# A change to a kernel

A Trainium2 kernel in raw Bass. Each change is traced through the code before it is run; then its result is given, and at the end why.

## The inputs

From the reference program:

~~~python
kernel_name = 'mk_gnn_preln_d1_gnn_r8_6da32f'
_drawn_inputs = setup_inputs
def setup_inputs(seed: int=0):
    np.random.seed(seed)
    _w = jnp.asarray
    def _rec_inputs():
        import jax
        import jax.numpy as jnp
        _gk = jax.random.key(seed)
        x = -0.0003713 + 1 * jax.random.normal(jax.random.fold_in(_gk, 1), (6250, 256), jnp.float32)
        _s = jax.random.randint(jax.random.fold_in(_gk, 2), (50000,), 0, 6250, jnp.int32)
        _d = jax.random.randint(jax.random.fold_in(_gk, 3), (50000,), 0, 6250, jnp.int32)
        _loop = jnp.arange(6250, dtype=jnp.int32)
        src = jnp.concatenate([_s, _d, _loop])
        dst = jnp.concatenate([_d, _s, _loop])
        _o = jnp.argsort(dst, stable=True)
        src = src[_o]
        dst = dst[_o]
        edge_attr_2 = -0.000414295 + 0.999828 * jax.random.normal(jax.random.fold_in(_gk, 12), (106250, 2), jnp.float32)
        node_vec1 = jax.random.uniform(jax.random.fold_in(_gk, 13), (6250, 1), jnp.float32, 0.0, 0.999957)
        return (x, src, dst, edge_attr_2, node_vec1)
    x, src, dst, edge_attr_2, node_vec1 = _rec_inputs()
    def _L0_gnn_setup():
        import jax, jax.numpy as jnp
        import numpy as np
        N_NODES = 6250
        N_EDGES = 100000
        D = 256
        EPS = 1e-08
        BN_EPS = 1e-05
        key = jax.random.key(seed)
        ks = jax.random.split(key, 11)
        return {'h': jax.random.normal(ks[0], (N_NODES, D), jnp.float32), 'eig': jax.random.normal(ks[1], (N_EDGES, 2), jnp.float32), 'snorm_n': jax.random.uniform(ks[2], (N_NODES, 1), jnp.float32), 'W1': jax.random.normal(ks[3], (2 * D, D), jnp.float32) * (1.0 / np.sqrt(2 * D)), 'b1': jnp.zeros((D,), jnp.float32), 'W2': jax.random.normal(ks[4], (4 * D, D), jnp.float32) * (1.0 / np.sqrt(4 * D)), 'b2': jnp.zeros((D,), jnp.float32), 'gamma': jnp.ones((D,), jnp.float32), 'beta': jnp.zeros((D,), jnp.float32), 'src': jax.random.randint(ks[5], (N_EDGES,), 0, N_NODES, jnp.int64 if jax.config.jax_enable_x64 else jnp.int32), 'dst': jax.random.randint(ks[6], (N_EDGES,), 0, N_NODES, jnp.int64 if jax.config.jax_enable_x64 else jnp.int32)}
    _L0_gnn_all = _L0_gnn_setup()
    _L0_gnn_in = {k: v for k, v in _L0_gnn_all.items() if k in ('W1', 'b1', 'W2', 'b2', 'gamma', 'beta')}
    del _L0_gnn_all
    return {'x': x, 'src': src, 'dst': dst, 'edge_attr_2': edge_attr_2, 'node_vec1': node_vec1, 'L0_gnn_W1': _L0_gnn_in['W1'], 'L0_gnn_b1': _L0_gnn_in['b1'], 'L0_gnn_W2': _L0_gnn_in['W2'], 'L0_gnn_b2': _L0_gnn_in['b2'], 'L0_gnn_gamma': _L0_gnn_in['gamma'], 'L0_gnn_beta': _L0_gnn_in['beta']}
def setup_inputs(seed=0):
    import zlib
    import numpy as np
    out = dict(_drawn_inputs(seed))
    spreads = {'L0_gnn_b1': (0.0, 0.292),
     'L0_gnn_b2': (0.0, 0.1),
     'L0_gnn_gamma': (1.0, 0.2),
     'L0_gnn_beta': (0.0, 0.1)}
    factors = {}
    for name, (base, spread) in spreads.items():
        noise = np.random.default_rng([zlib.crc32(name.encode()), seed]).standard_normal(out[name].shape)
        drawn = base * np.exp(spread * noise) if base else spread * noise
        out[name] = jnp.asarray(drawn.astype(out[name].dtype))
    for name, factor in factors.items():
        out[name] = (out[name] * factor).astype(out[name].dtype)
    return out
~~~

## The kernel

This version passes the check below. Parts that the changes do not touch are left out, as marked.

~~~python
from contextlib import ExitStack
import concourse.bass as bass
from concourse import mybir
F32 = mybir.dt.float32
I32 = mybir.dt.int32
U32 = mybir.dt.uint32
ALU = mybir.AluOpType
ACT = mybir.ActivationFunctionType
AX_X = mybir.AxisListType.X
P = 128
D = 256
HALVES = D // P
SUMS = 3
RUNS = 2
RUN_TILES = 2
TILES = RUNS * RUN_TILES
# ... lines 17 to 19 left out
RING = 3
GROUPS = 6
UNIT_RUNS = RING * RUNS
SUPER = 4
PARTS = HALVES + 1
# ... lines 25 to 30 stand in the diff
def build(nc, x, src, dst, eig, snorm, W1, b1, W2, b2, gamma, beta, out):
    N = x.shape[0]
    E = src.shape[0]
    tiles = -(-E // P)
    groups = -(-tiles // TILES)
    slots = groups * TILES
    all_runs = groups * RUNS
    periods, rest = divmod(groups, GROUPS)
    margin = -(-N // (groups // RING))
# ... lines 40 to 42 left out
    units = 2 * periods + 2
    per_period = GROUPS * TILES
    last_nb = N - (periods * NB - margin)
    segs = periods + 2
    seg_first = AHEAD - margin - NB
    full, tail_rows = divmod(N, P)
    supers = full // SUPER
    chunks = full + 1
# ... lines 51 to 53 left out
    assert full % SUPER == 0 and tail_rows and 0 < rest < GROUPS and periods % 2 == 0 and 0 < last_nb <= NB
    assert rows_in == full_rb + 1 and all_runs <= 512 and HALVES * NB <= 512 and margin <= P and seg_first <= 0
    assert segs % GEN_SEGS == 0 and 16 * GEN_SEGS * slots < 65536
    assert W - NB >= margin and margin + seg_first + NB > 0
    h_dram = nc.dram_tensor("h_rows", [N, D], F32).ap()
    init_dram = nc.dram_tensor("first_sums", [segs + 1, P, PLANES, NB], F32).ap()
    ctx = ExitStack()
    with ctx:
        def sb(name, shape, dt=F32):
            return ctx.enter_context(nc.sbuf_tensor(name, shape, dt))
# ... lines 64 to 67 left out
        xh = sb("xh", [P, chunks, D])
        y_t = sb("y_t", [P, HALVES, chunks * P])
        h_sb = y_t[:, :, :].rearrange("p h n -> p (h n)").rearrange("p (c n) -> p c n", n=D)
        acc = sb("acc", [P, 2, PLANES, W])
        ring = sb("ring", [P, RING * TILES, D + 1])
        grp = sb("grp", [P, D + 1])
        w1 = sb("w1", [P, 2 * HALVES, D])
        w2 = sb("w2", [P, 4 * HALVES, D])
        ident = sb("ident", [P, P])
        ones = sb("ones", [P, P])
        nodes_iota = sb("nodes_iota", [P, NB])
        small = sb("small", [P, 32])
        eps = small[:, 0:1]
# ... lines 81 to 92 left out
        edges_f = sb("edges_f", [P, 4, slots])
        edges_src = sb("edges_src", [P, slots], I32)
        idx = sb("idx", [P, 2, per_period], I32)
        sel = sb("sel", [P, 2, TILES, COLS])
        b_rows = sb("b_rows", [P, HALVES, NB])
        h_rows = sb("h_rows_sb", [P, 2, D])
        h_blk = sb("h_blk", [P, HALVES, NB])
        spread_b = sb("spread_b", [P, HALVES, NB])
        inv = sb("inv", [P, 2, NB])
        sn = sb("sn", [P, 2, NB])
        bn = sb("bn", [P, HALVES, periods + 1, 6])
        bases = sb("bases", [1, units, UNIT_RUNS], I32)
# ... lines 105 to 110 stand in the diff
        shift = sb("shift", [P, chunks])
        raw_n = rows_in * P
        raw = sb("raw", [P, 5, rows_in, P])
        raw_i = [raw[:, k].bitcast(I32) for k in (0, 1)]
        raw_f = [raw[:, k] for k in (2, 3, 4)]
        assert rows_in <= 4 * HALVES
        eig_sb = w2[:, 0:rows_in, :]
        thr = sb("thr", [P, all_runs], I32)
# ... lines 119 to 121 left out
        early_a = acc[:, 1, :, :].rearrange("p a n -> p (a n)")[:, 0:12 * (D + 1)].rearrange("p (t n) -> p t n", n=D + 1)
        early_b = flat[:, 0:16 * (D + 1)].rearrange("p (t n) -> p t n", n=D + 1)
        early_tiles = EARLY * TILES
        assert early_tiles == RING * TILES + 12 + 16
        e_mv = sb("e_mv", [P, early_tiles, 2])
        e_std = sb("e_std", [P, early_tiles])
        e_rstd = sb("e_rstd", [P, early_tiles])
        e_shift = sb("e_shift", [P, early_tiles])
        def early(t):
            if t < RING * TILES:
                return ring[:, t, :]
            if t < RING * TILES + 12:
                return early_a[:, t - RING * TILES, :]
            return early_b[:, t - RING * TILES - 12, :]
        first_in_slot = [g for k in range(RING) for g in range(EARLY, EARLY + RING) if g % RING == k]
        gen_sel = ring[:, 0:3, :].rearrange("p a n -> p (a n)")[:, 0:SUMS * NB].rearrange("p (v n) -> p v n", v=SUMS)
        gen_rows = ring[:, 4, 0:D]
# ... lines 139 to 143 left out
        group_ps = [bank[k][:, 0:D + 1] for k in (0, 1)]
# ... lines 145 to 165 left out
        acc_zeroed = sem("acc_zeroed")
        grp_consts = sem("grp_consts")
        ring_ones = sem("ring_ones")
# ... lines 169 to 171 left out
        x_loaded = sems("x_loaded", supers + 1)
# ... lines 173 to 176 left out
        h_ready = sem("h_ready")
        h_stored = sem("h_stored")
        xh_steps = sem("xh_steps")
# ... lines 180 to 184 left out
        gen_stored = sem("gen_stored")
        gen_loaded = sem("gen_loaded")
        idx_ready = sem("idx_ready")
        early_gathered = sems("early_gathered", EARLY)
        early_steps = sem("early_steps")
        early_var = sem("early_var")
        early_std = sem("early_std")
        early_inv = sem("early_inv")
        early_scale = sem("early_scale")
        early_ready = sem("early_ready")
        gathered = sems("gathered", RING)
# ... lines 196 to 200 left out
        added = sem("added")
# ... lines 202 to 223 left out
        y_turned = sem("y_turned")
        fin_ready = sem("fin_ready")
        out_stored = sem("out_stored")
        def super_of(s):
# ... lines 228 to 234 stand in the diff
            return isinstance(number, int) and number in values
        def block_of(j):
            if known(j, 0):
                return 0, margin, margin
            if known(j, periods):
# ... lines 240 to 254 stand in the diff
            period(periods, 0, rest)
            for p in range(rest, GROUPS):
                part(p, periods - 1, 1)
            for p in range(GROUPS):
                part(p, periods, 0)
        def carry_waits(engine):
            engine.sem_inc(waits_carried, 1)
        def fast(engine):
            engine.wait_ge(flag_ready, 1)
            return engine.value_load(flag[0:1, 0:1], min_val=0, max_val=1)
        block = ctx.enter_context(nc.Block())
        @block.sync
        def _(sp):
            def load_edges(a, to, loaded):
                sp.dma_start(to[:, 0:full_rb, :], a[0:full_rb * P * P].rearrange("(r t e) -> t r e", r=full_rb, t=P)
                             ).then_inc(loaded, 16)
            def load_edges_rest(a, to, loaded):
                sp.dma_start(to[0:rest_rows, full_rb, :],
                             a[full_rb * P * P:(full_rb * P + rest_rows) * P].rearrange("(t e) -> t e", e=P)
                             ).then_inc(loaded, 16)
                sp.dma_start(to[rest_rows:rest_rows + 1, full_rb, 0:tail_edges],
# ... lines 276 to 279 left out
            for s in range(supers + 1):
# ... lines 281 to 283 left out
                n, rows = super_of(s)
                sp.dma_start(xh[0:rows, super_chunks(s), :], super_rows(x, s)).then_inc(x_loaded[s], 16)
            sp.wait_ge(acc_zeroed, 1)
            sp.dma_start(init_dram[0], acc[:, 0, :, 0:NB]).then_inc(gen_stored, 16)
            for s in range(supers + 1):
                n, rows = super_of(s)
                sp.wait_ge(h_ready, s + 1)
                sp.dma_start(super_rows(h_dram, s), h_sb[0:rows, super_chunks(s), :]).then_inc(h_stored, 16)
            sp.wait_ge(h_stored, 16 * (supers + 1))
            sp.wait_ge(gen_stored, 16)
            with sp.If(fast(sp) == 0):
                with sp.Fori(0, segs) as m:
                    sp.wait_ge(gen_kept, m + 2)
                    carry_waits(sp)
                    sp.dma_start(init_dram[bass.ds(m + 1, 1), :, :, :].rearrange("a p s n -> p (a s) n"), gen_keep
                                 ).then_inc(gen_stored, 16)
                sp.wait_ge(gen_stored, 16 * (segs + 1))
                for m, to in ((0, AHEAD - NB), (1, AHEAD)):
                    sp.dma_start(acc[:, 0, :, to:to + NB], init_dram[m + 1]).then_inc(gen_loaded, 16)
            sp.nop()
            sp.wait_ge(tables_set, 1)
            for w, to in ((W1, w1), (W2, w2)):
                sp.dma_start(to[:, :, :], w.rearrange("(k p) n -> p k n", p=P)).then_inc(w_loaded, 16)
            def load_acc(m, b, to):
                at = sp.value_load(seg_at[0:1, m:m + 1] if isinstance(m, int) else seg_at[0:1, bass.ds(m, 1)],
                                   min_val=0, max_val=segs)
                sp.dma_start(acc[:, b, :, to:to + NB],
                             init_dram[bass.ds(at, 1), :, :, :].rearrange("a p s n -> p (a s) n")).then_inc(acc_loaded[b], 16)
            def load_rows(j, b):
                start, _, w = block_of(j)
                if not known(j, 0):
                    sp.wait_ge(h_turned, j)
                    carry_waits(sp)
                if w == NB:
                    sp.dma_start(h_rows[0:margin, :, :], h_dram[bass.ds(start, NB), :].rearrange("(c p) n -> p c n", c=2)
# ... lines 319 to 322 left out
                        sp.dma_start(h_rows[0:n, c, :], h_dram[start + c * margin:start + c * margin + n, :]
                                     ).then_inc(rows_loaded, 16)
                if not known(j, 0, 1):
                    sp.wait_ge(blk_done, j - 1)
# ... lines 327 to 333 stand in the diff
                        sp.wait_ge(passed, RING + GROUPS)
                        load_acc(2, 1, AHEAD)
                    elif not known(k, periods):
                        sp.wait_ge(acc_shifted, k)
                        carry_waits(sp)
                        load_acc(k + 2, 1 - b, AHEAD)
            edge_loop(sp, group, lambda p, j, b: None)
            for s in range(supers + 1):
                n, rows = super_of(s)
                sp.wait_ge(fin_ready, s + 1)
                sp.dma_start(super_rows(out, s), xh[0:rows, super_chunks(s), :]).then_inc(out_stored, 16)
            sp.wait_ge(out_stored, 16 * (supers + 1))
        @block.gpsimd
        def _(pool):
# ... lines 348 to 350 left out
            pool.memset(ident[:, :], 0.0).then_inc(consts, 1)
            pool.memset(ones[:, :], 1.0).then_inc(consts, 1)
            pool.memset(eps[:, :], NORM_EPS).then_inc(consts, 1)
            pool.wait_ge(consts, 3)
            pool.affine_select(out=ident[:, :], in_=ident[:, :], compare_op=ALU.not_equal, fill=1.0, base=0,
                               pattern=[[-1, P]], channel_multiplier=1).then_inc(consts, 1)
            pool.iota(nodes_iota[:, :].bitcast(I32), [[1, NB]], base=0, channel_multiplier=0).then_inc(consts, 1)
            paired = periods * GROUPS * RUNS
            pool.iota(thr[:, 0:paired], [[NB, periods], [0, GROUPS * RUNS]], base=-margin,
                      channel_multiplier=0).then_inc(thresholds, 1)
            pool.iota(thr[:, paired:all_runs], [[0, all_runs - paired]], base=periods * NB - margin,
                      channel_multiplier=0).then_inc(thresholds, 1)
            pool.iota(seg_gen[:, :], [[1, segs]], base=1, channel_multiplier=0).then_inc(thresholds, 1)
            pool.memset(ring[:, :, D], 1.0).then_inc(ring_ones, 1)
            pool.memset(early_a[:, :, D], 1.0).then_inc(early_ones, 1)
            pool.wait_ge(src_loaded, 16 * 3)
            pool.tensor_copy(raw_f[0], raw_i[0]).then_inc(edges_float, 1)
            def gather_early(g):
                for t in range(g * TILES, (g + 1) * TILES):
                    pool.indirect_dma_start(
                        out=early(t)[:, 0:D], out_offset=None, in_=x,
                        in_offset=bass.IndirectOffsetOnAxis(ap=edges_src[:, t:t + 1].bitcast(U32), axis=0),
                    ).then_inc(early_gathered[g], 16)
            pool.wait_ge(edges_copied, -(-rows_in // 4))
            for g in range(2 * RING):
# ... lines 376 to 385 left out
            pool.memset(early_b[:, :, D], 1.0).then_inc(early_ones, 1)
            for g in range(2 * RING, EARLY):
                gather_early(g)
            pool.wait_ge(h_stored, 16 * (supers + 1))
            with pool.If(fast(pool) == 0):
                for c in range(segs // GEN_SEGS):
                    with pool.Fori(0, GEN_SEGS * slots) as i:
# ... lines 393 to 396 left out
                        pool.indirect_dma_start(
                            out=gen_rows, out_offset=None, in_=h_dram,
                            in_offset=bass.IndirectOffsetOnAxis(ap=gen_idx.bitcast(U32), axis=0),
                        ).then_inc(gen_gathered[c], 16)
                pool.wait_ge(gen_kept, segs + 1)
# ... lines 402 to 409 stand in the diff
                if q == 0 or known(g, EARLY):
                    pool.wait_ge(idx_ready, k)
                pool.wait_ge(passed, g - EARLY + 2 + RING if known(g, EARLY, EARLY + 1) else 1 + RING if known(g, EARLY + 2) else g + 1)
                carry_waits(pool)
                for t in range(TILES):
                    pool.indirect_dma_start(
                        out=ring[:, q % RING * TILES + t, 0:D], out_offset=None, in_=h_dram,
                        in_offset=bass.IndirectOffsetOnAxis(
                            ap=idx[:, b, q * TILES + t:q * TILES + t + 1].bitcast(U32), axis=0),
                    ).then_inc(gathered[q % RING], 16)
            edge_loop(pool, group, lambda p, j, b: None)
        @block.tensor
        def _(pe):
            pe.wait_ge(consts, 5)
            fill = 0
            for a in range(3):
                pe.wait_ge(edges_float, a + 1)
                for first in range(0, rows_in, 4):
                    if fill >= 4:
                        pe.wait_ge(edges_copied, fill - 3)
                    for r in range(first, min(first + 4, rows_in)):
                        rows = min(P, slots - r * P)
                        last = pe.transpose(bank[fill % 4][:, (r - first) * P:(r - first) * P + rows],
                                            raw_f[a][0:rows, r, :], ident[0:rows, 0:rows])
# ... lines 434 to 441 left out
            with pe.If(fast(pe) == 0):
                pe.sem_inc(gen_summed, 1)
                def gen_tile(c, i, first, last):
# ... lines 445 to 447 left out
                    for h in range(HALVES):
                        rows = gen_rows[:, h * P:(h + 1) * P]
                        pe.matmul(bank[2 * h][:, 0:2 * NB], rows, gen_sel[:, 0:2, :].rearrange("p v n -> p (v n)"),
                                  start=first, stop=last, skip_group_check=True)
                        pe.matmul(bank[2 * h + 1][:, 0:NB], rows, gen_sel[:, 2, :], start=first, stop=last,
# ... lines 453 to 457 left out
                for c in range(segs // GEN_SEGS):
                    with pe.Fori(0, GEN_SEGS) as m:
                        pe.wait_ge(gen_kept, m + (c * GEN_SEGS + 1))
                        carry_waits(pe)
                        gen_tile(c, m * slots, True, False)
                        with pe.Fori(1, slots - 1) as t:
# ... lines 464 to 469 stand in the diff
                g = k * GROUPS + q
                if not known(g, 0, 1):
                    pe.wait_ge(grp_kept, g - 1)
                pe.wait_ge(sel_ready, g + 1)
                was_early = isinstance(g, int) and g < EARLY
                if was_early:
                    pe.wait_ge(early_ready, g + 1)
                    if g == RING:
                        pe.wait_ge(early_ones, 1)
                    if g == 2 * RING:
                        pe.wait_ge(early_ones, 2)
                else:
                    pe.wait_ge(gathered[q % RING], 16 * TILES * (2 * k + (q // RING + 1 - first_in_slot[q % RING] // RING)))
                for i in range(RUN_TILES):
                    for u in range(RUNS):
                        t = u * RUN_TILES + i
                        last = pe.matmul(group_ps[q % 2][u * COLS:(u + 1) * COLS, :], sel[:, q % 2, t, :],
                                         early(g * TILES + t) if was_early else ring[:, q % RING * TILES + t, :],
                                         start=(i == 0), stop=(i == RUN_TILES - 1), tile_position=(0, u * COLS), skip_group_check=True)
                last.then_inc(passed, 1)
            def turn_group(g, k):
                pe.wait_ge(grp_kept, g + 1)
                if not known(g, 0):
                    pe.wait_ge(added, RUNS * g - (RUNS - 1))
                to = turned_ps[k]
                for h in range(HALVES):
                    pe.transpose(to[:, h * P:(h + 1) * P], grp[:, h * P:(h + 1) * P], ident[:, :])
                pe.matmul(to[:, HALVES * P:PARTS * P], grp[:, D:D + 1].to_broadcast([P, P]), ident[:, :], start=True, stop=True,
                          skip_group_check=True).then_inc(grp_turned, 1)
            def dense(to, weights, c, of, w, start, stop):
                for ho in range(HALVES):
                    for h in range(HALVES):
                        last = pe.matmul(to[:, ho, 0:w], weights[:, c * HALVES + h, ho * P:(ho + 1) * P], of[:, h, :],
# ... lines 503 to 512 left out
            def product(p, j, b):
# ... lines 514 to 517 left out
                if p == 0:
                    if not known(j, 0):
                        pe.wait_ge(diff_ready, j)
                    pe.wait_ge(rows_loaded, 16 * (j + 1 + (w > margin and w < NB)))
                    for h in range(HALVES):
                        for c in range(-(-w // margin)):
                            n = min(margin, w - c * margin)
                            last = pe.transpose(feat_ps[:, h, c * margin:c * margin + n],
                                                h_rows[0:n, c, h * P:(h + 1) * P], ident[0:n, 0:n])
                    last.then_inc(h_turned, 1)
                if p == 1:
                    if known(j, 0):
# ... lines 530 to 532 left out
                if p == 2:
                    if known(j, periods):
                        pe.wait_ge(added, all_runs)
                    else:
                        pe.wait_ge(added, (j + 1) * (RUNS * GROUPS))
                    a_product(0)
                    a_product(1)
                if p == 3:
                    pe.wait_ge(b_ready, j + 1)
                    a_product(2)
                    if not known(j, 0):
# ... lines 544 to 547 left out
                    add_out(1, sums_of[0], w, None)
                if p == 5:
                    pe.wait_ge(val_ready, 2 * j + 2)
                    add_out(2, sums_of[1], w, None)
# ... lines 552 to 558 stand in the diff
                    turn_group(g - 1, (q + 1) % 2)
                if known(g, groups - 1):
                    turn_group(g, q % 2)
            def product_and_last(p, j, b):
                if p == 0 and not known(j, 0):
# ... lines 564 to 570 stand in the diff
                n, rows = super_of(s)
                pe.wait_ge(y_ready, s + 1)
# ... lines 573 to 582 stand in the diff
            act.dma_start(eig_sb[:, 0:full_rb, :],
                          eig[0:full_rb * P * P, :].rearrange("(r t e) k -> t r (e k)", r=full_rb, t=P)
                          ).then_inc(eig_loaded, 16)
            act.wait_ge(edges_cleared, 3)
# ... lines 587 to 592 left out
            for v, to in ((b1, b1_t), (b2, b2_t), (gamma, gamma_t), (beta, beta_t)):
                act.dma_start(to[:, :], v.rearrange("(h p) -> p h", p=P)).then_inc(small_loaded, 16)
            act.wait_ge(consts, 5)
            def root(s):
                n, rows = super_of(s)
                act.wait_ge(var_ready, s + 1)
                act.activation(std[0:rows, super_chunks(s)], mv[0:rows, super_chunks(s), 1], ACT.Sqrt, bias=eps[0:rows, :]
                               ).then_inc(std_ready, 1)
            def normal(s):
                n, rows = super_of(s)
                act.wait_ge(scale_ready, s + 1)
                for c in range(s * SUPER, s * SUPER + n):
                    last = act.activation(h_sb[0:rows, c, :], xh[0:rows, c, :], ACT.Relu, bias=shift[0:rows, c:c + 1],
                                          scale=rstd[0:rows, c:c + 1])
                last.then_inc(h_ready, 1)
            def take_edges(a, to):
                for i, first in enumerate(range(0, rows_in, 4)):
                    fill = a * (-(-rows_in // 4)) + i
                    m = min(4 * P, slots - first * P)
# ... lines 612 to 617 stand in the diff
                if s == 4:
                    take_edges(1, edges_f[:, DST, :])
                if s == 6:
                    take_edges(2, edges_f[:, W_, :])
                    act.wait_ge(edges_copied, 3 * (-(-rows_in // 4)))
# ... lines 623 to 646 stand in the diff
                act.activation(grp[:, :], group_ps[q % 2], ACT.Copy).then_inc(grp_kept, 1)
            def part(p, j, b):
                start, off, w = block_of(j)
                if p == 0:
                    act.wait_ge(h_turned, j + 1)
                    if not known(j, 0):
# ... lines 653 to 655 left out
                if p == 1:
                    if not known(j, periods):
                        act.wait_ge(added, (j + 1) * (RUNS * GROUPS))
                        if not known(j, 0):
# ... lines 660 to 662 left out
                    for h in range(HALVES):
                        last = act.activation(b_rows[:, h, 0:w], feat_ps[:, h, 0:w], ACT.Identity, bias=b1_t[:, h:h + 1])
                    last.then_inc(b_ready, 1)
                if p == 5:
# ... lines 667 to 675 stand in the diff
            act.wait_ge(bn_ready, 1)
            for s in range(supers + 1):
                n, rows = super_of(s)
                m = slice(s * SUPER * P, s * SUPER * P + (n - 1) * P + rows)
                for h in range(HALVES):
                    last = act.activation(y_t[:, h, m], y_t[:, h, m], ACT.Relu, bias=bn_shift[:, h:h + 1],
                                          scale=bn_scale[:, h:h + 1])
                last.then_inc(y_ready, 1)
        @block.vector
        def _(dve):
# ... lines 686 to 701 left out
            def take_records():
# ... lines 703 to 707 left out
                link(dve.scalar_tensor_tensor(out=mask[1], in0=rel, scalar=float(WINDOW - 1), in1=mask[0],
                                              op0=ALU.is_le, op1=ALU.mult))
                link(dve.tensor_reduce(count[:, 0:1], mask[1], AX_X, ALU.add))
            def cast_votes():
# ... lines 712 to 714 left out
                link(dve.scalar_tensor_tensor(out=base_in, in0=base_rel, scalar=float(W - WINDOW), in1=base_thr,
                                              op0=ALU.is_le, op1=ALU.mult))
                link(dve.tensor_reduce(count[:, 1:2], base_in, AX_X, ALU.add))
                dve.tensor_tensor(vote, count[:, 0:1], count[:, 1:2], ALU.add).then_inc(voted, 1)
                dve.tensor_copy(bases[:, :, :].rearrange("p a k -> p (a k)")[:, 0:all_runs], base_rel[0:1, :]
                                ).then_inc(bases_set, 1)
            def set_flag():
# ... lines 722 to 727 stand in the diff
                dve.wait_ge(x_loaded[s], 16)
                for c in range(n):
                    last = dve.bn_stats(st[0:rows, c, :], xh[0:rows, s * SUPER + c, :])
                last.then_inc(ln_steps, 1)
            def inverse(s):
                n, rows = super_of(s)
                dve.wait_ge(std_ready, s + 1)
                dve.reciprocal(rstd[0:rows, super_chunks(s)], std[0:rows, super_chunks(s)]).then_inc(prep, 1)
                chained[0] += 1
            def variance(s):
                n, rows = super_of(s)
                dve.wait_ge(ln_steps, s + 1)
                for c in range(n):
                    last = dve.bn_aggr(mv[0:rows, s * SUPER + c, :], stats[0:rows, s % 2, c, :])
                last.then_inc(var_ready, 1)
            def offset(s):
                n, rows = super_of(s)
                dve.wait_ge(prep, chained[0])
                dve.wait_ge(var_ready, s + 1)
                dve.scalar_tensor_tensor(out=shift[0:rows, super_chunks(s)], in0=mv[0:rows, super_chunks(s), 0], scalar=-1.0,
                                         in1=rstd[0:rows, super_chunks(s)], op0=ALU.mult, op1=ALU.mult).then_inc(scale_ready, 1)
            for s in range(supers + 1):
# ... lines 750 to 756 left out
                    set_consts()
                if s == 5:
                    take_records()
                if s == 7:
# ... lines 761 to 766 stand in the diff
            with dve.If(fast(dve) == 0):
                steps = 4
                dve.wait_ge(ring_ones, 1)
# ... lines 770 to 777 stand in the diff
                dve.tensor_copy(seg_at[:, :], seg_gen[:, :])
                dve.tensor_single_scalar(gen_nodes, nodes_iota[:, :], float(seg_first - NB), ALU.add).then_inc(gen_steps, 1)
                with dve.Fori(0, segs) as m:
                    n0 = m * slots
                    dve.wait_ge(gen_steps, m * (slots * steps + 1) + 1)
                    dve.wait_ge(gen_summed, n0 + 1)
                    dve.tensor_single_scalar(gen_nodes, gen_nodes, float(NB), ALU.add).then_inc(gen_steps, 1)
                    with dve.Fori(0, slots) as t:
# ... lines 786 to 788 left out
                        dve.tensor_copy(gen_idx, edges_src[:, bass.ds(t, 1)]).then_inc(gen_steps, 1)
                        dve.tensor_copy(gen_words[:, REL + 2:REL + 4], edges_f[:, ABS_W:W_ + 1, bass.ds(t, 1)].rearrange(
                            "p v t -> p (v t)")).then_inc(gen_steps, 1)
                        dve.tensor_copy(gen_words[:, 0:1], edges_f[:, DST, bass.ds(t, 1)]).then_inc(gen_steps, 1)
# ... lines 793 to 796 left out
                        dve.tensor_scalar(gen_sel[:, 1, :], gen_sel[:, 0, :], gen_words[:, REL + 2:REL + 3], None, ALU.mult)
                        dve.tensor_scalar(gen_sel[:, 2, :], gen_sel[:, 0, :], gen_words[:, REL + 3:REL + 4], None, ALU.mult
                                          ).then_inc(gen_sel_ready, 1)
                    dve.wait_ge(gen_summed, n0 + (slots + 1))
                    dve.wait_ge(gen_stored, 16 * m + 16)
# ... lines 802 to 811 left out
            dve.sem_inc(tables_set, 1)
            base_regs = [[dve.alloc_register(f"base{u}_{r}") for r in range(UNIT_RUNS)] for u in (0, 1)]
            def window(q, u):
                return dve.snap(base_regs[q // RING][q % RING * RUNS + u], min_val=0, max_val=W - WINDOW)
            def stage(k, b, n):
                dve.tensor_copy(idx[:, b, 0:n], edges_src[:, bass.ds(k * per_period, n)]).then_inc(idx_ready, 1)
            def select(k, q):
                g = k * GROUPS + q
                dve.wait_ge(passed, g + RING - 1)
                at = bass.ds(g * TILES, TILES)
                s = sel[:, q % 2, :, 0:SEL].rearrange("p t (v n) -> p t v n", v=SUMS)
                dve.tensor_tensor(s[:, :, 0, :], nodes_iota[:, 0:WINDOW].unsqueeze(1).to_broadcast([P, TILES, WINDOW]),
                                  rel[:, at].unsqueeze(2).to_broadcast([P, TILES, WINDOW]), ALU.is_equal).then_inc(sel_steps, 1)
                dve.wait_ge(sel_steps, g + 1)
                dve.tensor_tensor(s[:, :, 1:SUMS, :], s[:, :, 0:1, :].to_broadcast([P, TILES, 2, WINDOW]),
                                  edges_f[:, ABS_W:W_ + 1, at].rearrange("p v t -> p t v").unsqueeze(3).to_broadcast(
                                      [P, TILES, 2, WINDOW]), ALU.mult).then_inc(sel_ready, 1)
            def add(g, q, b):
                dve.wait_ge(grp_turned, g + 1)
                turned = turned_ps[q % 2].rearrange("p (h u c) -> p h u c", h=PARTS, u=RUNS)
                for u in range(RUNS):
# ... lines 833 to 835 left out
                    to = acc[:, b, :, nodes].rearrange("p (v h) n -> p v h n", v=SUMS)
# ... lines 837 to 842 left out
            def value(v, spread, inverse_of, j, n, to, w):
# ... lines 844 to 849 left out
                return dve.tensor_tensor(to, spread_b[:, :, 0:w],
                                         inverse_of.unsqueeze(1).to_broadcast([P, HALVES, w]), ALU.mult)
            def finish(j, b):
                start, off, w = block_of(j)
                nodes = bass.ds(start, w)
                dve.wait_ge(sn_loaded[b], 16 * (j // 2 + 1) if isinstance(j, int) else 8 * (j + (2 - b)))
                dve.wait_ge(out_done, j + 1)
                if known(j, 0):
                    dve.wait_ge(h_stored, 16 * (supers + 1))
                for h in range(HALVES):
                    last = dve.scalar_tensor_tensor(out=y_t[:, h, nodes], in0=out_ps[:, h, 0:w], scalar=b2_t[:, h:h + 1],
                                                    in1=sn[:, b, 0:w], op0=ALU.add, op1=ALU.mult)
                step(j, STEPS, last)
                for h in range(HALVES):
                    last = dve.bn_stats(bn[:, h, bass.ds(j, 1), :].rearrange("p a k -> p (a k)"), y_t[:, h, nodes])
                last.then_inc(blk_done, 1)
            def part(p, j, b):
                start, off, w = block_of(j)
                to = [acc[:, b, v * PARTS:v * PARTS + HALVES, off:off + w] for v in range(SUMS)]
                deg, weight_abs, weight = [acc[:, b, v * PARTS + HALVES, off:off + w] for v in range(SUMS)]
                inv_deg, inv_abs = inv[:, 0, 0:w], inv[:, 1, 0:w]
                if p == 1:
                    if known(j, periods):
                        dve.wait_ge(added, all_runs)
                    else:
                        dve.wait_ge(added, (j + 1) * (RUNS * GROUPS))
                    if not known(j, 0):
                        finish(j - 1, 1 - b)
                    if not known(j, 0):
                        dve.wait_ge(diff_ready, j)
                    dve.tensor_single_scalar(inv_deg, deg, 1.0, ALU.max)
                    step(j, 1, dve.tensor_single_scalar(inv_abs, weight_abs, SUM_EPS, ALU.add))
                    dve.reciprocal(inv[:, :, 0:w], inv[:, :, 0:w]).then_inc(rows_ready, 1)
                if p == 2:
                    dve.wait_ge(rows_ready, j + 1)
                    dve.wait_ge(b_ready, j + 1)
                    value(0, deg, inv_deg, j, 2, to[0], w).then_inc(val_ready, 1)
                if p == 3:
                    value(1, weight_abs, inv_abs, j, 4, to[1], w).then_inc(val_ready, 1)
# ... lines 889 to 927 stand in the diff
                    dve.reg_load(base_regs[q // RING][0:n], bases[0:1, bass.ds(a, 1), 0:n].rearrange("p a k -> p (a k)"))
                if q >= 2:
                    if q == 2:
                        if not known(k, 0):
                            dve.wait_ge(acc_shifted, k)
                            dve.wait_ge(acc_loaded[b], 16 * ((k + b) // 2) if isinstance(k, int) else 8 * (k + b))
                    add(k * GROUPS + q - 2, q - 2, b)
                elif not known(k, 0):
                    add(k * GROUPS + q - 2, GROUPS + q - 2, 1 - b)
                if known(k, periods) and q == rest - 1:
                    for m in (q - 1, q):
                        add(k * GROUPS + m, m, b)
                else:
# ... lines 941 to 955 stand in the diff
            chain = [0]
            def bn_link(ins):
                chain[0] += 1
                ins.then_inc(bn_steps, 1)
                dve.wait_ge(bn_steps, chain[0])
            dve.wait_ge(blk_done, periods + 1)
            for h in range(HALVES):
                last = dve.bn_aggr(bn_mv[:, h, :], bn[:, h, :, :].rearrange("p a k -> p (a k)"))
            last.then_inc(bn_var, 1)
            dve.wait_ge(bn_root, 1)
            bn_link(dve.reciprocal(bn_std, bn_std))
# ... lines 967 to 973 stand in the diff
                for c in range(0, n, 2):
                    m = min(2, n)
                    to = xh[0:rows, s * SUPER + c:s * SUPER + c + m, :]
                    last = dve.tensor_tensor(to, to, bank[2 * (s % 4) + c // 2][0:rows, 0:m * D].rearrange(
                        "p (c n) -> p c n", c=m), ALU.add)
# ... lines 979 to 996 left out
~~~

## The check

Each version is built for the chip and then run in the instruction-level simulator with its race detector on. The run must end, and the outputs must be finite and agree with the reference within bounds. A version can fail by a data race, a semaphore race, a deadlock, NaN or inf, wrong values, a read of memory that it has not written, or a refusal by the build. The simulator fills memory that was never written with NaN and refuses most reads of bytes that still belong to an earlier tile.

## Change 1, to the kernel above

~~~diff
--- before.py
+++ after.py
@@ -25,6 +25,9 @@
 PLANES = SUMS * PARTS
 GEN_SEGS = 4
 EARLY = 10
+LEAD = 6
+ADDING = 24
+EARLY_BESIDE = {5: 0, 7: 1, 8: 2, 9: 3, 10: 4, 11: 5}
 REL, DST, ABS_W, W_ = 0, 1, 2, 3
 NORM_EPS = 1e-5
 SUM_EPS = 1e-8
@@ -105,6 +108,7 @@
         seg_at = sb("seg_at", [1, segs], I32)
         seg_gen = sb("seg_gen", [1, segs], I32)
         stats = sb("stats", [P, 2, SUPER, 6])
+        early_stats = sb("early_stats", [P, 2, TILES, 6])
         mv = sb("mv", [P, chunks, 2])
         std = sb("std", [P, chunks])
         rstd = sb("rstd", [P, chunks])
@@ -228,7 +232,7 @@
             return (SUPER, P) if s < supers else (1, tail_rows)
         def super_rows(t, s):
             n, rows = super_of(s)
-            return t[s * SUPER * P:s * SUPER * P + (n - 1) * P + rows, :].rearrange("(c p) n -> p c n", c=n)
+            return t[s * SUPER * P:s * SUPER * P + (n - 1) * P + rows, :].rearrange("(p c) n -> p c n", c=n)
         def super_chunks(s):
             return slice(s * SUPER, s * SUPER + super_of(s)[0])
         def known(number, *values):
@@ -240,15 +244,18 @@
                 return periods * NB - margin, 0, last_nb
             return j * NB - margin, 0, NB
         def edge_loop(engine, group, part):
-            def period(k, b, n):
+            def period(k, b, n, adds_residual=False):
                 for q in range(n):
-                    group(k, b, q)
+                    group(k, b, q, adds_residual)
                     if not known(k, 0):
                         part(q, k - 1, 1 - b)
             period(0, 0, GROUPS)
             period(1, 1, GROUPS)
-            period(2, 0, GROUPS)
-            with engine.Fori(0, (periods - 4) // 2) as i:
+            period(2, 0, GROUPS, True)
+            with engine.Fori(0, (ADDING - 2) // 2) as i:
+                period(2 * i + 3, 1, GROUPS, True)
+                period(2 * i + 4, 0, GROUPS, True)
+            with engine.Fori((ADDING - 2) // 2, (periods - 4) // 2) as i:
                 period(2 * i + 3, 1, GROUPS)
                 period(2 * i + 4, 0, GROUPS)
             period(periods - 1, 1, GROUPS)
@@ -327,7 +334,7 @@
                     carry_waits(sp)
                 sp.dma_start(sn[:, b, 0:w], snorm[bass.ds(start, w), :].rearrange("n k -> k n").to_broadcast([P, w])
                              ).then_inc(sn_loaded[b], 16)
-            def group(k, b, q):
+            def group(k, b, q, adds_residual):
                 if q == 2:
                     load_rows(k, b)
                     if known(k, 0):
@@ -402,8 +409,7 @@
                 pool.memset(ring[:, :, D], 1.0).then_inc(ring_ones, 1)
                 pool.wait_ge(ring_ones, 2)
             pool.nop()
-            pool.sem_inc(ring_ones, 1)
-            def group(k, b, q):
+            def group(k, b, q, adds_residual):
                 g = k * GROUPS + q
                 if isinstance(g, int) and g < EARLY:
                     return
@@ -464,6 +470,7 @@
                             gen_tile(c, m * slots + t, False, False)
                         gen_tile(c, m * slots + (slots - 1), False, True)
                 pe.wait_ge(gen_kept, segs + 1)
+                pe.wait_ge(ring_ones, 2)
             pe.nop()
             pe.sem_inc(passed, RING)
             def sum_group(k, q):
@@ -552,7 +559,7 @@
                 if p == GROUPS:
                     pe.wait_ge(abs_ready, j + 1)
                     add_out(3, sums_of[2], w, out_done)
-            def group(k, b, q):
+            def group(k, b, q, adds_residual):
                 g = k * GROUPS + q
                 sum_group(k, q)
                 if not known(g, 0):
@@ -564,7 +571,7 @@
                     product(GROUPS, j - 1, 1 - b)
                 product(p, j, b)
             pe.wait_ge(grp_consts, 2)
-            pe.wait_ge(ring_ones, 2)
+            pe.wait_ge(ring_ones, 1)
             edge_loop(pe, group, product_and_last)
             product(GROUPS, periods, 0)
             for s in range(supers + 1):
@@ -573,10 +580,10 @@
                 if s >= 4:
                     pe.wait_ge(fin_ready, s - 3)
                 for c in range(n):
-                    m = (s * SUPER + c) * P
+                    m = s * SUPER * P + c
                     for h in range(HALVES):
                         last = pe.transpose(bank[2 * (s % 4) + c // 2][0:rows, c % 2 * D + h * P:c % 2 * D + (h + 1) * P],
-                                            y_t[:, h, m:m + rows], ident[:, :])
+                                            y_t[:, h, m:m + n * (rows - 1) + 1:n], ident[:, :])
                 last.then_inc(y_turned, 1)
         @block.scalar
         def _(act):
@@ -612,6 +619,16 @@
                     act.wait_ge(edges_turned, fill + 1)
                     act.activation(to[:, first * P:first * P + m], bank[fill % 4][:, 0:m], ACT.Copy
                                    ).then_inc(edges_copied, 1)
+            def early_root(g):
+                at = slice(g * TILES, (g + 1) * TILES)
+                act.wait_ge(early_var, g + 1)
+                act.activation(e_std[:, at], e_mv[:, at, 1], ACT.Sqrt, bias=eps[:, :]).then_inc(early_std, 1)
+            def early_normal(g):
+                act.wait_ge(early_scale, g + 1)
+                for t in range(g * TILES, (g + 1) * TILES):
+                    row = early(t)[:, 0:D]
+                    last = act.activation(row, row, ACT.Relu, bias=e_shift[:, t:t + 1], scale=e_rstd[:, t:t + 1])
+                last.then_inc(early_ready, 1)
             take_edges(0, edges_src)
             for s in range(supers + 1):
                 root(s)
@@ -623,24 +640,19 @@
                     act.activation(edges_f[:, ABS_W, :], edges_f[:, W_, :], ACT.Abs).then_inc(edges_copied, 1)
                 if s:
                     normal(s - 1)
+                if s in EARLY_BESIDE:
+                    g = EARLY_BESIDE[s]
+                    early_root(g)
+                    if g:
+                        early_normal(g - 1)
             normal(supers)
             act.wait_ge(small_loaded, 64)
-            def early_root(g):
-                at = slice(g * TILES, (g + 1) * TILES)
-                act.wait_ge(early_var, g + 1)
-                act.activation(e_std[:, at], e_mv[:, at, 1], ACT.Sqrt, bias=eps[:, :]).then_inc(early_std, 1)
-            def early_normal(g):
-                act.wait_ge(early_scale, g + 1)
-                for t in range(g * TILES, (g + 1) * TILES):
-                    row = early(t)[:, 0:D]
-                    last = act.activation(row, row, ACT.Relu, bias=e_shift[:, t:t + 1], scale=e_rstd[:, t:t + 1])
-                last.then_inc(early_ready, 1)
-            def group(k, b, q):
+            def group(k, b, q, adds_residual):
                 g = k * GROUPS + q
-                if isinstance(g, int) and g + 1 < EARLY:
-                    early_normal(g + 1)
-                    if g + 2 < EARLY:
-                        early_root(g + 2)
+                if isinstance(g, int) and g + LEAD - 1 < EARLY:
+                    early_normal(g + LEAD - 1)
+                    if g + LEAD < EARLY:
+                        early_root(g + LEAD)
                 act.wait_ge(passed, g + RING + 1)
                 if not known(g, 0):
                     act.wait_ge(grp_turned, g)
@@ -667,9 +679,6 @@
                     act.wait_ge(diff_ready, j + 1)
                     diff = acc[:, b, 2 * PARTS:2 * PARTS + HALVES, off:off + w]
                     act.activation(diff, diff, ACT.Abs).then_inc(abs_ready, 1)
-            early_root(0)
-            early_root(1)
-            early_normal(0)
             edge_loop(act, group, part)
             act.wait_ge(bn_var, 1)
             act.activation(bn_std, bn_mv[:, :, 1], ACT.Sqrt, bias=eps[:, :]).then_inc(bn_root, 1)
@@ -722,6 +731,24 @@
                 dve.wait_ge(vote_sum, 1)
                 link(dve.tensor_single_scalar(ok, bank[7][:, 0:1], float(E + P * all_runs), ALU.is_equal))
                 dve.tensor_copy(flag[:, :], ok).then_inc(flag_ready, 1)
+            def early_statistics(g):
+                st = early_stats[:, g % 2]
+                dve.wait_ge(early_gathered[g], 16 * TILES)
+                for t in range(TILES):
+                    last = dve.bn_stats(st[:, t, :], early(g * TILES + t)[:, 0:D])
+                last.then_inc(early_steps, 1)
+                dve.wait_ge(early_steps, g + 1)
+                for t in range(TILES):
+                    last = dve.bn_aggr(e_mv[:, g * TILES + t, :], st[:, t, :])
+                last.then_inc(early_var, 1)
+            def early_offset(g):
+                at = slice(g * TILES, (g + 1) * TILES)
+                dve.wait_ge(early_std, g + 1)
+                dve.reciprocal(e_rstd[:, at], e_std[:, at]).then_inc(early_inv, 1)
+                dve.wait_ge(early_var, g + 1)
+                dve.wait_ge(early_inv, g + 1)
+                dve.scalar_tensor_tensor(out=e_shift[:, at], in0=e_mv[:, at, 0], scalar=-1.0, in1=e_rstd[:, at],
+                                         op0=ALU.mult, op1=ALU.mult).then_inc(early_scale, 1)
             def statistics(s):
                 n, rows = super_of(s)
                 st = stats[:, s % 2]
@@ -761,6 +788,11 @@
                     cast_votes()
                 if s == 9:
                     set_flag()
+                if s in EARLY_BESIDE:
+                    g = EARLY_BESIDE[s]
+                    early_statistics(g)
+                    if g:
+                        early_offset(g - 1)
             inverse(supers)
             offset(supers)
             dve.wait_ge(edges_copied, 3 * (-(-rows_in // 4)) + 1)
@@ -770,8 +802,7 @@
                 dve.sem_inc(gen_kept, 1)
                 dve.memset(rel, -1.0)
                 dve.wait_ge(bases_set, 1)
-                for g in range(2 * RING):
-                    dve.wait_ge(early_gathered[g], 16 * TILES)
+                dve.wait_ge(early_ready, LEAD - 1)
                 dve.wait_ge(early_ones, 1)
                 dve.memset(bases[:, :, :], 0)
                 dve.wait_ge(gen_stored, 16)
@@ -889,39 +920,18 @@
                 if p == 4:
                     step(j, 8, value(2, weight, inv_abs, j, 6, to[2], w))
                     dve.tensor_tensor(to[2], to[2], h_blk[:, :, 0:w], ALU.subtract).then_inc(diff_ready, 1)
-            def add_residual(s):
-                n, rows = super_of(s)
-                dve.wait_ge(h_ready, s + 1)
-                to = xh[0:rows, super_chunks(s), :]
-                dve.tensor_tensor(to, to, h_sb[0:rows, super_chunks(s), :], ALU.add).then_inc(xh_steps, 1)
-            def early_statistics(g):
-                st = stats[:, g % 2]
-                dve.wait_ge(early_gathered[g], 16 * TILES)
-                for t in range(TILES):
-                    last = dve.bn_stats(st[:, t, :], early(g * TILES + t)[:, 0:D])
-                last.then_inc(early_steps, 1)
-                dve.wait_ge(early_steps, g + 1)
-                for t in range(TILES):
-                    last = dve.bn_aggr(e_mv[:, g * TILES + t, :], st[:, t, :])
-                last.then_inc(early_var, 1)
-            def early_offset(g):
-                at = slice(g * TILES, (g + 1) * TILES)
-                dve.wait_ge(early_std, g + 1)
-                dve.reciprocal(e_rstd[:, at], e_std[:, at]).then_inc(early_inv, 1)
-                dve.wait_ge(early_var, g + 1)
-                dve.wait_ge(early_inv, g + 1)
-                dve.scalar_tensor_tensor(out=e_shift[:, at], in0=e_mv[:, at, 0], scalar=-1.0, in1=e_rstd[:, at],
-                                         op0=ALU.mult, op1=ALU.mult).then_inc(early_scale, 1)
-            half = (supers + 1) // 2
-            residual_at = {1: [[0], [half], [1], [half + 1], [2], [half + 2]],
-                           2: [[3], [half + 3], [4], [half + 4], [5], [half + 5, supers]]}
-            assert supers == 2 * half
-            def group(k, b, q):
+            def add_residual(c):
+                rows = tail_rows if known(c, full) else P
+                to = xh[0:rows, bass.ds(c, 1), :]
+                dve.tensor_tensor(to, to, h_sb[0:rows, bass.ds(c, 1), :], ALU.add).then_inc(xh_steps, 1)
+            half = full // 2
+            assert ADDING == half and full == 2 * half
+            def group(k, b, q, adds_residual):
                 g = k * GROUPS + q
-                if isinstance(g, int) and g + 1 < EARLY:
-                    early_offset(g + 1)
-                    if g + 2 < EARLY:
-                        early_statistics(g + 2)
+                if isinstance(g, int) and g + LEAD - 1 < EARLY:
+                    early_offset(g + LEAD - 1)
+                    if g + LEAD < EARLY:
+                        early_statistics(g + LEAD)
                 if q % RING == 0:
                     n = min(RING, rest - q) * RUNS if known(k, periods) else UNIT_RUNS
                     a = 2 * k + q // RING
@@ -941,15 +951,19 @@
                     select(k, q + 1)
                 if q == 2 and not known(k, 0, 1, periods):
                     stage(k + 1, 1 - b, rest * TILES if known(k, periods - 1) else per_period)
-                if known(k, 1, 2):
-                    for s in residual_at[k][q]:
-                        add_residual(s)
+                if q == 0:
+                    if known(k, 2):
+                        dve.wait_ge(h_ready, supers + 1)
+                    if adds_residual:
+                        add_residual(k - 2)
+                        add_residual(k + (half - 2))
+                    if known(k, periods - 1):
+                        for c in (half - 1, full - 1, full):
+                            add_residual(c)
             stage(1, 1, per_period)
             stage(2, 0, per_period)
             dve.wait_ge(small_loaded, 64)
-            early_statistics(0)
-            early_statistics(1)
-            early_offset(0)
+            dve.wait_ge(gen_stored, 16)
             select(0, 0)
             edge_loop(dve, group, part)
             finish(periods, 0)
@@ -967,7 +981,7 @@
             bn_link(dve.tensor_tensor(bn_scale, bn_std, gamma_t[:, :], ALU.mult))
             bn_link(dve.tensor_tensor(bn_shift, bn_mv[:, :, 0], bn_scale, ALU.mult))
             dve.tensor_tensor(bn_shift, beta_t[:, :], bn_shift, ALU.subtract).then_inc(bn_ready, 1)
-            dve.wait_ge(xh_steps, supers + 1)
+            dve.wait_ge(xh_steps, full + 1)
             for s in range(supers + 1):
                 n, rows = super_of(s)
                 dve.wait_ge(y_turned, s + 1)
~~~

### Trace

1. The hunks, in order.
 - Constants `LEAD`, `ADDING`, `EARLY_BESIDE`.
 - New SBUF buffer `early_stats`, [P, 2, 4, 6] fp32.
 - `super_rows`: row order inside a super, for x, h_dram and out.
 - `edge_loop`: flag `adds_residual`; the Fori is split in two.
 - Pool: one increment of `ring_ones` removed. PE: waits on `ring_ones` become 2 (slow path) and 1 (common).
 - Final PE transposes: strided columns of `y_t`.
 - ACT and DVE: early groups 0 to 5 move beside the layer norm, the rest run with `LEAD`.
 - DVE slow path: `early_gathered` waits become `early_ready`.
 - DVE residual: one chunk at a time over `xh` and `h_sb`; new wait on `gen_stored`; `xh_steps` target becomes `full + 1`.

2. Numbers. N = 6250 gives full = 48, tail_rows = 106, supers = 12, chunks = 49. E = 106250 gives 831 tiles, groups = 208, slots = 832, periods = 34, rest = 4. margin = ceil(6250/69) = 91. Blocks load as two chunks of margin, so NB = 182 and last_nb = 6250 - 6097 = 153. The assertion `ADDING == half` holds: 24 = 48/2.

3. Does the split loop still visit each period? i in 0..10 gives k = 3..24, i in 11..14 gives 25..32, and 33 and 34 follow. All five `group` functions take the fourth argument, and the default serves `period(periods, 0, rest)`. No period is lost.

4. Residual count. k = 2 adds chunks 0 and 24; k = 3 adds 1 and 25; k = 24 adds 22 and 46; k = 33 adds 23, 47, 48. That is 23*2 + 3 = 49 increments, equal to `xh_steps, full + 1`. `known(c, full)` is true only for integer 48, which gives 106 rows; a loop chunk has 128. The largest dynamic chunk is 46, inside 49.

5. `h_sb` is a view of `y_t`, and `finish` overwrites it. Can a chunk be lost before its add? `finish(k-2)` runs in period k at p = 1, after the q = 0 adds. Half 0 is written up to element (k-2)*182 + 91, half 1 from 6272, which is chunk 24.5.
 - k = 2: elements 0..90 (chunk 0) and 6272..6362 (chunk 24). Both are added at q = 0.
 - k = 3: up to 273 (chunk 1) and 6545 (chunk 25). Both are added.
 - k = 24: up to 4095 (chunk 15) and chunk 40, both long added.
 - k = 32, in the part without adds: up to 5551 (chunk 21) and 11823 (chunk 46). Chunks up to 22 and 46 were added by k = 24.
 - k = 33: chunks 23, 47, 48 are added at q = 0; `finish(31)` then reaches chunk 22 and 46.
 The write never overtakes the add: while the adds run, 182 is below 256, and in the part without adds the lead gained by k = 24 suffices, as the k = 32 case shows.

6. Is the read at q = 0 ordered before that write? Both are VectorE, a strict FIFO by the Trainium skill's page on TensorE. Between them, `select(k, 2)` in group q = 1 waits on `sel_steps` from an instruction issued after the add. The other side, ACT's writes of `h_sb` and reads of `xh`, is covered by `dve.wait_ge(h_ready, supers + 1)` before the first add at k = 2. SP's store reads `h_sb` only, and `finish(0)` still waits on `h_stored`.

7. The row order. x row s*512 + 4p + c lands in `xh[p, 4s + c]`; h goes back to the same row; out takes the same form. `y_t` is in node order, so the transpose must take nodes s*512 + c + 4p. Slice `m:m + n*(rows-1)+1:n` with n = 4, rows = 128 gives 128 columns, the last at m + 508; for c = 3 that is s*512 + 511. For s = 12, n = 1 gives 6144..6249. The bank position c and the final add use the same c. ACT's Relu covers the whole super before `y_ready`. A strided fp32 stationary operand may be slow, yet every element is addressed along its partition, so values agree.

8. `ring_ones`. Fast path: one increment from the memset, and PE waits for 1. Slow path: the second memset follows `gen_kept`, giving 2; PE waits for 2 inside the If, then 1 passes. The DVE wait for 1 precedes the second increment causally. No wait needs the removed increment.

9. What did the removed increment order besides? PE was held until Pool saw `h_stored`. Now DVE could reach `add` sooner and write `acc[:, 0]` while SP's first `init_dram[0]` store reads it. The new `dve.wait_ge(gen_stored, 16)` stands before `select(0, 0)` and all adds, so this closes. Pool's gathers from h_dram keep their own `h_stored` wait; SP's row loads too. Banks 0 to 3 hold edge transposes: PE's first `sum_group` waits on `sel_ready`, which DVE raises after `edges_copied` reaches 7, so ACT has read them.

10. Early chain, first trips. DVE at s = 5 waits `early_gathered[0]` at 64 and makes `early_var` 1; ACT at s = 5 makes `early_std` 1. DVE at s = 7: statistics(1), then offset(0) on `early_std` 1, giving `early_scale` 1; ACT at s = 7: root(1), normal(0). At s = 11: statistics(5), offset(4); root(5), normal(4). Then group(0, 0): offset(5) and statistics(6), normal(5) and root(6). Group g = 4 ends with offset(9) and normal(9); g + 6 = 10 stops the rest. Totals are 10 each. PE at g waits `early_ready` g + 1, already raised well ahead.

11. Could this interlock? Each ACT wait of `root`, `normal`, `early_root` and `early_normal` at s needs DVE work of the same s, and that DVE work needs ACT work of an earlier entry. Pool's gathers of groups 0 to 5 start after `edges_copied` 2, from ACT before its loop. Lines inside Pool's loop and before groups 6 to 9 are left out; printed lines show no dependence on the edge loop.

12. `early_stats`, 192 bytes per partition, is written by bn_stats, and bn_aggr follows a wait on `early_steps`. Slot reuse: statistics(6) overwrites slot 0 last read by aggr(4), and offset(4) waited on `early_var` 5. Statistics(7) follows offset(5), which waited on `early_var` 6. Separate storage from `stats` also removes overlap with the layer norm's slots.

13. Slow path. DVE waits `early_ready` 5, so ACT has finished in-place work on groups 0 to 4 before ring or acc become scratch. Group 5 was gathered, since statistics(5) waited; its normal waits for `early_scale` 6, raised after the slow part. `early_ready` cannot pass 5 there, so the wait is unambiguous.

14. Weighing. No step found a fault. The riskiest new access is the chunk-wise read of `h_sb` while `finish` refills the same bytes as `y_t`; the `q == 0` placement before p = 1, with 182 against 256 elements per period while the adds run and the lead gained by k = 24 after that, closes it. Second is the early start of the adds, closed by `gen_stored`. The left-out Pool waits and dynamic-slice register use remain small risks. The forecast is a pass.

Verdict before the run: it passes the check (chance of passing: 82 in 100).

### Result

The version passed the check. It also gave the right result on a Trainium2 chip.

## Why change 1 passed

A near version failed with a data race:

~~~text
RaceCondition: Single-core race (core 0)
WRITE(acc) without proper synchronization with prior op READ(acc) that updates gen_stored to 16, but this WRITE only waited on gen_stored >= 0. The prior op is SDMA packets on HWDGE queue of SP (qSPDynamicHW) engines 0,1,2,3,4,5,6,7,8,9,10,11,12,13,14,15 (#19 on engine 0).
Prior Instruction I-73 :  SP DMACopy wait:S[acc_zeroed]>=1 out=[dt.float32@first_sums_set:[[182, 1152], [1, 1], [1, 182]]] in=[dt.float32@acc_set:[[7128, 128], [396, 9], [1, 182]]] queue=qSPDynamicHW mode=Copy oob_is_err=True cce_op=AluOpType.bypass single_packet=False ant_dge_precooked=False  update:S[gen_stored]+=16
[cut]
~~~

From that version to this one:

~~~diff
--- before.py
+++ after.py
@@ -964,4 +964,5 @@
             stage(2, 0, per_period)
             dve.wait_ge(small_loaded, 64)
+            dve.wait_ge(gen_stored, 16)
             select(0, 0)
             edge_loop(dve, group, part)
~~~

The weakest place is the first addition into `acc[:, 0]`. SP's `sp.dma_start(init_dram[0], acc[:, 0, :, 0:NB]).then_inc(gen_stored, 16)` still reads those bytes, and in the passing version `dve.wait_ge(gen_stored, 16)` stands before `select(0, 0)` and so before every `add`.

Change 1 removes `pool.sem_inc(ring_ones, 1)`, which Pool gave only after `pool.wait_ge(h_stored, 16 * (supers + 1))`, and lowers PE's common wait to `pe.wait_ge(ring_ones, 1)`. Through PE, that old chain likely held the first sums behind the later stores of SP. `finish(0)` waits on `h_stored`, but only after the first adds.

The near version differs by exactly that DVE line. Its message names the store: the input pattern `[396, 9], [1, 182]` is `acc` over 9 planes and 182 nodes, and the write "only waited on gen_stored >= 0". The writing instruction is cut off; it is likely `add`, whose store lines are partly left out.

The deciding rule comes from the message: an engine's write over bytes a DMA still reads needs proper synchronization with that read, as here by a wait on that DMA's semaphore. The Trainium skill's DMA page agrees that only the full 16 means all data landed. The version also gave the right result on a chip; the near version was not run there.

The trace in hindsight. The forecast was right. Step 9 decided it: it asked what the removed increment ordered besides the ones column, found the read of `acc[:, 0]` by the first store, and closed it with `dve.wait_ge(gen_stored, 16)`. Step 14 ranked that place second, behind the `h_sb` and `y_t` overlap; the near run shows the second was the live one.



Recounted: 23 * 2 + 3 = 49 residual adds, 11 and 4 loop trips, 192 bytes of `early_stats`. Step 11 rests partly on left-out lines in Pool's and the vector engine's loops, as it says of Pool. The pass settles, for the path the inputs take, the row order and the early chain. Which branch of `fast` ran is not printed, so steps 8 and 13 stay open for the other.

To carry over. When a semaphore increment or a larger wait is removed from a setup phase, list every earlier DMA that it also held back, and check that the first writer of each such DMA's source waits on that DMA's own semaphore or is still ordered behind its completion by another chain.
